# A change to a kernel

A Trainium2 kernel in Tile for eight cores. Each change is traced through the code before it is run; then its result is given, and at the end why.

## The reference

~~~python
import numpy as np
import jax
import jax.numpy as jnp
def _softmax(x, axis=-1):
    return jax.nn.softmax(x, axis=axis)
def _gelu(x):
    return jax.nn.gelu(x, approximate=True)
def _silu(x):
    return jax.nn.silu(x)
def _sigmoid(x):
    return jax.nn.sigmoid(x)
def _layernorm(x, axis=-1, eps=1e-5):
    m = jnp.mean(x, axis=axis, keepdims=True)
    v = jnp.var(x, axis=axis, keepdims=True)
    return (x - m) / jnp.sqrt(v + eps)
def _scatter_add(tgt, idx, src, axis=0):
    return tgt.at[idx].add(src)
def _segment_sum(src, seg, n):
    return jax.ops.segment_sum(src, seg, n)
kernel_name = 'mk_adj_preln_d2_adj_512_a20f2c'
def setup_float32(seed: int = 0):
    np.random.seed(seed)
    _w = jnp.asarray
    def _rec_inputs():
        import jax
        import jax.numpy as jnp
        _gk = jax.random.key(0)
        x = -0.0002928 + 1 * jax.random.normal(jax.random.fold_in(_gk, 1), (4096, 512), jnp.float32)
        _a = jax.random.bernoulli(jax.random.fold_in(_gk, 2), 0.00390625, (4096, 4096))
        _a = jnp.logical_or(_a, jnp.swapaxes(_a, -1, -2))
        _a = jnp.logical_or(_a, jnp.eye(4096, dtype=bool))
        _af = _a.astype(jnp.float32)
        _af = _af * jax.random.uniform(jax.random.fold_in(_gk, 3), (4096, 4096), jnp.float32, 0.05, 1)
        adj = _af
        return x, adj
    x, adj = _rec_inputs()
    def _L0_gnn_setup():
        import jax, jax.numpy as jnp
        import numpy as np
        N = 8192
        D = 512
        key = jax.random.key(0)
        k_h, k_a, k_q, k_k, k_v = jax.random.split(key, 5)
        H = jax.random.normal(k_h, (N, D), dtype=jnp.float32)
        A = jax.random.uniform(k_a, (N, N), dtype=jnp.float32)
        W_Q = jax.random.uniform(k_q, (D, D), dtype=jnp.float32)
        W_K = jax.random.uniform(k_k, (D, D), dtype=jnp.float32)
        W_V = jax.random.uniform(k_v, (D, D), dtype=jnp.float32)
        return {'H': H, 'A': A, 'W_Q': W_Q, 'W_K': W_K, 'W_V': W_V}
    _L0_gnn_all = _L0_gnn_setup()
    _L0_gnn_in = {k: v for k, v in _L0_gnn_all.items() if k in ('W_Q', 'W_K', 'W_V', )}
    del _L0_gnn_all
    def _L1_gnn_setup():
        import jax, jax.numpy as jnp
        import numpy as np
        N, DIN, F, H = (4096, 512, 64, 8)
        EPS = float(np.finfo(np.float64).eps)
        key = jax.random.key(0)
        ks = jax.random.split(key, 6)
        scale_k = (6.0 / (DIN + F)) ** 0.5
        scale_a = (6.0 / (F + 1)) ** 0.5
        return {'x': jax.random.normal(ks[0], (N, DIN), jnp.float32), 'adj': jax.random.normal(ks[1], (N, N), jnp.float32), 'kernels': jax.random.uniform(ks[2], (H, DIN, F), jnp.float32, -scale_k, scale_k), 'attn_self': jax.random.uniform(ks[3], (H, F), jnp.float32, -scale_a, scale_a), 'attn_neigh': jax.random.uniform(ks[4], (H, F), jnp.float32, -scale_a, scale_a), 'biases': jnp.zeros((H, F), jnp.float32)}
    _L1_gnn_all = _L1_gnn_setup()
    _L1_gnn_in = {k: v for k, v in _L1_gnn_all.items() if k in ('kernels', 'attn_self', 'attn_neigh', 'biases', )}
    del _L1_gnn_all
    return {
        "x": x,
        "adj": adj,
        "L0_gnn_W_Q": _L0_gnn_in["W_Q"],
        "L0_gnn_W_K": _L0_gnn_in["W_K"],
        "L0_gnn_W_V": _L0_gnn_in["W_V"],
        "L1_gnn_kernels": _L1_gnn_in["kernels"],
        "L1_gnn_attn_self": _L1_gnn_in["attn_self"],
        "L1_gnn_attn_neigh": _L1_gnn_in["attn_neigh"],
        "L1_gnn_biases": _L1_gnn_in["biases"],
    }
def reference_float32(x, adj, L0_gnn_W_Q, L0_gnn_W_K, L0_gnn_W_V, L1_gnn_kernels, L1_gnn_attn_self, L1_gnn_attn_neigh, L1_gnn_biases):
    import jax
    import jax.numpy as jnp
    def _L0_gnn_ref(H, A, W_Q, W_K, W_V):
        import jax, jax.numpy as jnp
        import numpy as np
        N = 8192
        D = 512
        scale = 1.0 / jnp.sqrt(jnp.asarray(H.shape[1], dtype=H.dtype))
        HQ = H @ W_Q
        HK = H @ W_K
        scores = jnp.einsum('nd,md->nm', HQ, HK)
        scores = scores * A * scale
        attn = jax.nn.softmax(scores, axis=1)
        return attn @ (H @ W_V)
    def _L1_gnn_ref(x, adj, kernels, attn_self, attn_neigh, biases):
        import jax, jax.numpy as jnp
        import numpy as np
        N, DIN, F, H = (4096, 512, 64, 8)
        EPS = float(np.finfo(np.float64).eps)
        mask = (adj > 0).astype(x.dtype)
        outs = []
        for h in range(kernels.shape[0]):
            feats = x @ kernels[h]
            a_s = feats @ attn_self[h]
            a_n = feats @ attn_neigh[h]
            diff = a_s[:, None] - a_n[None, :]
            dense = jnp.exp(-(diff * diff)) * mask
            dense = dense / (dense.sum(axis=1, keepdims=True) + EPS)
            outs.append(dense @ feats + biases[h])
        out = jnp.concatenate(outs, axis=-1)
        return jax.nn.relu(out)
    h = jnp.maximum(_layernorm(x, axis=-1), 0.0)
    x = x + _L0_gnn_ref(h, adj, L0_gnn_W_Q, L0_gnn_W_K, L0_gnn_W_V)
    h = jnp.maximum(_layernorm(x, axis=-1), 0.0)
    x = x + _L1_gnn_ref(h, adj, L1_gnn_kernels, L1_gnn_attn_self, L1_gnn_attn_neigh, L1_gnn_biases)
    return x
_drawn_inputs = setup_float32
def setup_float32(seed=0):
    import zlib
    import numpy as np
    out = dict(_drawn_inputs(seed))
    spreads = {'L1_gnn_biases': (0.0, 0.8)}
    factors = {'L0_gnn_W_Q': 8.0,
     'L0_gnn_W_K': 7.871,
     'L1_gnn_kernels': 8.0,
     'L1_gnn_attn_self': 8.0,
     'L1_gnn_attn_neigh': 8.0}
    for name, (base, spread) in spreads.items():
        noise = np.random.default_rng([zlib.crc32(name.encode()), seed]).standard_normal(out[name].shape)
        drawn = base * np.exp(spread * noise) if base else spread * noise
        out[name] = jnp.asarray(drawn.astype(out[name].dtype))
    for name, factor in factors.items():
        out[name] = (out[name] * factor).astype(out[name].dtype)
    return out
def setup_inputs():
    return {k: jnp.asarray(v).astype(jnp.bfloat16) for k, v in setup_float32(0).items()}
def reference(**inputs):
    out = reference_float32(**{k: v.astype(jnp.float32) for k, v in inputs.items()})
    return jax.tree.map(lambda v: v.astype(jnp.bfloat16), out)
~~~

## The kernel

This version passes the check below.

~~~python
import math
import concourse.bass as bass
import concourse.tile as tile
from concourse import mybir
from concourse.masks import make_identity
F32 = mybir.dt.float32
BF = mybir.dt.bfloat16
I16 = mybir.dt.int16
AF = mybir.ActivationFunctionType
OP = mybir.AluOpType
AX = mybir.AxisListType
PSUM = bass.MemoryType.PSUM
N, D, H, F = 4096, 512, 8, 64
R = 512
NT = 4
MT = 32
W65 = F + 1
FE = H * W65
PW = FE + 128
GROUPS = [list(range(8))]
LN_EPS = 1e-5
EPS = float(2.0**-52)
C_ERF = 4.0 / math.sqrt(math.pi)
def input_shard_spec():
    return {"x": (("core_a", "core_b", "hbm"), None), "adj": (("core_a", "core_b", "hbm"), None)}
def kernel(tc, ins, outs):
    nc = tc.nc
    x, adj = ins["x"], ins["adj"]
    wq, wk, wv = ins["L0_gnn_W_Q"], ins["L0_gnn_W_K"], ins["L0_gnn_W_V"]
    kern, a_self, a_neigh, bias = (
        ins["L1_gnn_kernels"], ins["L1_gnn_attn_self"], ins["L1_gnn_attn_neigh"], ins["L1_gnn_biases"],
    )
    out = outs[0]
    GATHER = "R p f -> S p R f"
    ENG = {mybir.EngineType.PE, mybir.EngineType.Activation, mybir.EngineType.DVE}
    PB = 8 * PW * 2
    HB = 24 * 1024
    EB = HB + 32 * 1024
    NB = EB + 16 * 1024
    GB = NB + 32 * 1024
    MB = GB + 4096
    BANK = 2048
    EH = 4
    with (
        tc.tile_pool(name="keep", bufs=1) as keep,
        tc.tile_pool(name="keep_a", bufs=1) as keep_a,
        tc.tile_pool(name="wk0", bufs=2) as wk0,
        tc.tile_pool(name="ps", bufs=1, space=PSUM) as ps,
    ):
        order = tc.manual_schedule(engines=ENG)
        order.__enter__()
        xl = [keep.tile([128, D], BF, name=f"xl{t}") for t in range(NT)]
        for t in range(NT):
            (nc.sync, nc.scalar)[t % 2].dma_start(out=xl[t][:], in_=x[t * 128:(t + 1) * 128, :])
        identb = keep.tile([128, 128], BF, name="identb")
        identf = keep.tile([128, 128], F32, name="identf")
        eps_t = keep.tile([128, 2], F32, name="eps_t")
        mhalf = keep.tile([128, 2], F32, name="mhalf")
        nc.vector.memset(eps_t[:], LN_EPS)
        nc.vector.memset(mhalf[:], -0.5)
        zeros = keep_a.tile([128, 512], BF, name="zeros", offset=MB + 8192)
        nc.vector.memset(zeros[:], 0.0)
        make_identity(nc, identf[:])
        nc.vector.tensor_copy(identb[:], identf[:])
        wq_s = keep_a.tile([128, 4, D], BF, name="wq_s", offset=0)
        wk_s = keep_a.tile([128, 4, D], BF, name="wk_s", offset=4096)
        wkT = keep_a.tile([128, 4, D], BF, name="wkT", offset=8192)
        hqT = keep_a.tile([128, 4, R], BF, name="hqT", offset=12288)
        hTl = keep_a.tile([128, 4, 4, 128], BF, name="hTl", offset=16384)
        hl = keep_a.tile([128, 4, D], BF, name="hl", offset=20480)
        hTp = [keep_a.tile([128, 8, 4, 128], BF, name=f"hTp{c}", offset=HB + c * 8192) for c in range(NT)]
        hnp = [keep_a.tile([128, 8, D], BF, name=f"hnp{c}", offset=NB + c * 8192) for c in range(NT)]
        gT = keep_a.tile([128, 4, R], BF, name="gT", offset=GB)
        x2 = keep.tile([128, NT, D], F32, name="x2")
        pays = [keep.tile([128, PW], BF, name=f"pay{t}") for t in range(NT)]
        biasb = keep.tile([128, H * F], BF, name="biasb")
        idx = keep.tile([128, 1], F32, name="idx")
        idn = keep.tile([128, 1], F32, name="idn")
        hidx = keep.tile([128, H], F32, name="hidx")
        selS = keep.tile([128, H], F32, name="selS")
        selN = keep.tile([128, H], F32, name="selN")
        cS = keep.tile([128, 1], F32, name="cS")
        cN = keep.tile([128, 1], F32, name="cN")
        split = keep.tile([96, R], BF, name="split")
        kcat = keep.tile([128, 4, H, F], BF, name="kcat")
        w96 = keep.tile([128, 4, 96], F32, name="w96")
        wv_s = keep.tile([128, 4, D], BF, name="wv_s")
        def ln_scalars(*batches):
            outs_ = []
            for srcs in batches:
                n = len(srcs)
                st = wk0.tile([128, n, 6], F32, name="st")
                mv = wk0.tile([128, n, 2], F32, name="mv")
                rs = wk0.tile([128, n], F32, name="rs")
                ve = wk0.tile([128, n], F32, name="ve")
                nm = wk0.tile([128, n], F32, name="nm")
                for i, src in enumerate(srcs):
                    nc.vector.bn_stats(st[:, i, :], src)
                    nc.vector.bn_aggr(mv[:, i, :], st[:, i, :])
                nc.gpsimd.tensor_tensor(ve[:], mv[:, :, 1], eps_t[:, 0:n], op=OP.add)
                nc.gpsimd.tensor_tensor(rs[:], ve[:], mhalf[:, 0:n], op=OP.pow)
                if n == 1:
                    nc.gpsimd.tensor_scalar(nm[:], mv[:, :, 0], rs[:, 0:1], -1.0, op0=OP.mult, op1=OP.mult)
                outs_.append((n, mv, rs, nm))
            for n, mv, rs, nm in outs_:
                if n > 1:
                    nc.vector.scalar_tensor_tensor(nm[:], mv[:, :, 0], -1.0, rs[:], op0=OP.mult, op1=OP.mult)
            return [(rs[:, i:i + 1], nm[:, i:i + 1]) for n, mv, rs, nm in outs_ for i in range(n)]
        def weave(order, **gens):
            for ch in order.replace(" ", ""):
                if ch == "c":
                    with tc.high_priority():
                        next(gens[ch], None)
                else:
                    next(gens[ch], None)
        def pt_tile():
            return ps.tile([128, 8, 128], BF, name="pt", bufs=2, offset=0)
        nc.sync.dma_start(out=wk_s[:], in_=wk[:, :].rearrange("(k p) d -> p k d", p=128))
        nc.sync.dma_start(out=wq_s[:], in_=wq[:, :].rearrange("(k p) d -> p k d", p=128))
        def load_adj(t):
            adjs.append(wk0.tile([128, N], BF, name="adjt", bufs=2))
            nc.sync.dma_start(out=adjs[t][:], in_=adj[t * 128:(t + 1) * 128, :])
        att = keep_a.tile([128, 2, H * F], BF, name="att", offset=MB)
        adjs = [wk0.tile([128, N], BF, name="adjt", bufs=2)]
        nc.sync.dma_start(out=adjs[0][:], in_=adj[0:128, :])
        def wk_tr(d):
            pt = pt_tile()
            for i in range(4):
                nc.tensor.transpose(pt[:, i, :], wk_s[:, i, d * 128:(d + 1) * 128], identb[:])
            nc.scalar.copy(wkT[:, d, :], pt[:, 0:4, :].rearrange("p a b -> p (a b)"))
        for k in range(4):
            nc.sync.dma_start(
                out=kcat[:, k, :, :], in_=kern[:, k * 128:(k + 1) * 128, :].rearrange("h p f -> p h f"))
        for i, a in enumerate((a_self, a_neigh)):
            nc.sync.dma_start(
                out=att[:, i, :], in_=a[:, :].flatten().unsqueeze(0).to_broadcast([128, H * F]))
        def warm(n):
            pw = ps.tile([128, 512], F32, name="warm", offset=7 * BANK)
            for _ in range(n):
                nc.tensor.matmul(pw[:], zeros[:, 0:128], zeros[:], start=True, stop=True)
        warm(13)
        lns = ln_scalars([xl[0][:], xl[1][:]], [xl[2][:], xl[3][:]])
        for t in range(NT):
            rs, nm = lns[t]
            nc.scalar.activation(hl[:, t, :], xl[t][:], AF.Relu, bias=nm, scale=rs)
        for t in range(NT):
            pt = pt_tile()
            for k in range(4):
                nc.tensor.transpose(pt[:, k, :], hl[:, t, k * 128:(k + 1) * 128], identb[:])
            nc.vector.tensor_copy(hTl[:, t, :, :], pt[:, 0:4, :])
            warm(1)
        with tc.collective(
            replica_groups=GROUPS, shared_outs=[a[:] for a in (*hTp, *hnp)], sems=8) as cc:
            for c in range(NT):
                cc.remote_dma_broadcast_einops(
                    hTp[c][:].rearrange("p r k n -> p r (k n)"), hTl[:, c, :, :].rearrange("p k n -> p (k n)"),
                    remote_sem=cc.sems[c], repeat=GATHER)
            for c in range(NT):
                cc.remote_dma_broadcast_einops(hnp[c][:], hl[:, c, :], remote_sem=cc.sems[4 + c], repeat=GATHER)
            for c in range(NT):
                cc.wait_inc(cc.sems[c], 16, acquire=[hTp[c][:]])
            for c in range(NT):
                cc.wait_inc(cc.sems[4 + c], 16, acquire=[hnp[c][:]])
        def prep():
            nc.gpsimd.iota(
                idx[:], pattern=[[0, 1]], base=0, channel_multiplier=1, allow_small_or_imprecise_dtypes=True)
            nc.gpsimd.iota(
                hidx[:], pattern=[[1, H]], base=0, channel_multiplier=0, allow_small_or_imprecise_dtypes=True)
            for b in (32, 64):
                nc.vector.tensor_scalar(idx[b:b + 32, :], idx[b:b + 32, :], float(-b), None, op0=OP.add)
            nc.vector.tensor_scalar(idn[:], idx[:], -8.0, None, op0=OP.add)
            nc.vector.tensor_scalar(selS[:], hidx[:], idx[:, 0:1], None, op0=OP.is_equal)
            nc.vector.tensor_scalar(selN[:], hidx[:], idn[:, 0:1], None, op0=OP.is_equal)
            nc.vector.tensor_reduce(cS[:], selS[:], axis=AX.X, op=OP.add)
            nc.vector.tensor_reduce(cN[:], selN[:], axis=AX.X, op=OP.add, negate=True)
            nc.gpsimd.memset(w96[:], 0.0)
            yield
            for k in range(4):
                for i in range(2):
                    pr = keep_a.tile([128, H, F], F32, name="pr", offset=MB + 2048, bufs=2)
                    nc.gpsimd.tensor_tensor(
                        pr[:], kcat[:, k, :, :], att[:, i, :].rearrange("p (h f) -> p h f", f=F), op=OP.mult)
                    nc.vector.tensor_reduce(w96[:, k, i * 8:i * 8 + 8], pr[:], axis=AX.X, op=OP.add)
                nc.gpsimd.tensor_copy(w96[:, k, 32:48], w96[:, k, 0:16])
                nc.gpsimd.tensor_copy(w96[:, k, 64:80], w96[:, k, 0:16])
                yield
            for t in range(NT):
                nc.gpsimd.memset(pays[t][:, 0:FE], 1.0)
                nc.gpsimd.memset(pays[t][:, FE:], 0.0)
        def proj(w, src, dst, between=None):
            for d in range(4):
                pu = ps.tile([128, R], F32, name="pu", bufs=2, offset=2 * BANK)
                for k in range(4):
                    nc.tensor.matmul(pu[:], w[:, k, d * 128:(d + 1) * 128], src(k), start=k == 0, stop=k == 3)
                if d % 2 == 0:
                    nc.vector.tensor_copy(dst[:, d, :], pu[:])
                else:
                    last = nc.scalar.copy(dst[:, d, :], pu[:])
                if between is not None:
                    between(d)
            return last
        pg = prep()
        next(pg)
        gate = proj(wq_s, lambda k: hTl[:, :, k, :], hqT, wk_tr)
        with tc.issue_after(gate.ins):
            adjs.append(wk0.tile([128, N], BF, name="adjt", bufs=2))
            nc.scalar.dma_start(out=adjs[1][:], in_=adj[128:256, :])
            nc.scalar.dma_start(out=wv_s[:], in_=wv[:, :].rearrange("(k p) d -> p k d", p=128))
            nc.scalar.dma_start(
                out=biasb[:], in_=bias[:, :].flatten().unsqueeze(0).to_broadcast([128, H * F]))
        proj(wkT, lambda k: hqT[:, k, :], gT)
        maskT = keep_a.tile([128, MT, R], BF, name="maskT", offset=MB)
        def masks(t):
            av = adjs[t][:].rearrange("p (r q) -> p r q", r=8)
            lo, hi = av[:, 0:4, :], av[:, 4:8, :]
            nc.vector.tensor_scalar(lo, lo, 0.0, None, op0=OP.is_gt)
            nc.vector.tensor_scalar(hi, hi, 0.0, 16.0, op0=OP.is_gt, op1=OP.mult)
            yield
            nc.vector.tensor_tensor(lo, lo, hi, op=OP.add)
            yield
            nc.vector.tensor_scalar(av[:, 2:4, :], av[:, 2:4, :], 4.0, None, op0=OP.mult)
            nc.vector.tensor_tensor(av[:, 0:2, :], av[:, 0:2, :], av[:, 2:4, :], op=OP.add)
            nc.vector.tensor_scalar(av[:, 1, :], av[:, 1, :], 2.0, None, op0=OP.mult)
            nc.vector.tensor_tensor(av[:, 0, :], av[:, 0, :], av[:, 1, :], op=OP.add)
            yield
            pt = pt_tile()
            for c in range(4):
                nc.tensor.transpose(pt[:, c, :], av[:, 0, c * 128:(c + 1) * 128], identb[:])
            packed = wk0.tile([128, 4, 128], I16, name="packed", bufs=1)
            nc.vector.tensor_copy(packed[:], pt[:, 0:4, :])
            yield
            mv = maskT[:].bitcast(I16).rearrange("p (c r) n -> p r c n", r=8)
            for r in range(8):
                nc.vector.tensor_scalar(
                    mv[:, r, :, t * 128:(t + 1) * 128], packed[:], 14 - r, 0x4000,
                    op0=OP.logical_shift_left, op1=OP.bitwise_and)
                if r in (3, 7):
                    yield
        scale = 1.0 / math.sqrt(D)
        st_ = {}
        def scores(t):
            sas = []
            mx = wk0.tile([128, 4], F32, name="mx")
            nmx = wk0.tile([128, 1], F32, name="nmx")
            sm = wk0.tile([128, 4], F32, name="sm")
            av = adjs[t][:].rearrange("p (r c n) -> p c r n", r=8, c=NT)
            st_[t] = (sas, nmx, sm, [])
            for c in range(4):
                pss = ps.tile([128, 8, 128], F32, name="pss", bufs=2, offset=4 * BANK)
                for hh in range(2):
                    for k in range(4):
                        nc.tensor.matmul(
                            pss[:, hh * 4:(hh + 1) * 4, :], gT[:, k, t * 128:(t + 1) * 128],
                            hTp[c][:, hh * 4:(hh + 1) * 4, k, :], start=k == 0, stop=k == 3)
                sa = keep_a.tile([128, 8, 128], F32, name="sa", bufs=4, offset=EB)
                sas.append(sa)
                nc.vector.tensor_tensor_reduce(
                    sa[:], pss[:], av[:, c, :, :], scale, -3.0e38, OP.mult, OP.max, mx[:, c:c + 1])
                if c == 3:
                    nc.vector.tensor_reduce(nmx[:], mx[:], axis=AX.X, op=OP.max, negate=True)
                yield
        def exp(t, c):
            sas, nmx, sm, p = st_[t]
            pc = wk0.tile([128, 8, 128], BF, name="p", bufs=4)
            p.append(pc)
            nc.scalar.activation(
                pc[:], sas[c][:], AF.Exp, bias=nmx[:, 0:1], scale=1.0, accum_out=sm[:, c:c + 1])
        def attend(t, nxt):
            p = st_[t][3]
            pu = ps.tile([128, D], F32, name="pU", offset=3 * BANK)
            st_[t] += (pu,)
            pTs = []
            def tr(c):
                pt = pt_tile()
                for r in range(8):
                    nc.tensor.transpose(pt[:, r, :], p[c][:, r, :], identb[:])
                pT = wk0.tile([128, 8, 128], BF, name="pT", bufs=3)
                nc.scalar.copy(pT[:], pt[:])
                pTs.append(pT)
            def mm(c):
                for r in range(8):
                    nc.tensor.matmul(
                        pu[:], pTs[c][:, r, :], hnp[c][:, r, :], start=c + r == 0, stop=c == 3 and r == 7)
            for c in range(5):
                if c < 4:
                    tr(c)
                    yield
                    if nxt is not None and c > 0:
                        exp(nxt, c - 1)
                if c > 0:
                    mm(c - 1)
                    yield
            if nxt is not None:
                exp(nxt, 3)
        def chain(t):
            sm, pu = st_[t][2], st_[t][4]
            rsm = wk0.tile([128, 1], F32, name="rsm")
            nc.vector.tensor_reduce(rsm[:], sm[:], axis=AX.X, op=OP.add)
            nc.vector.reciprocal(rsm[:], rsm[:])
            u = keep_a.tile([128, D], BF, name="u", offset=20736)
            nc.vector.tensor_scalar(u[:], pu[:], rsm[:, 0:1], None, op0=OP.mult)
            yield
            pt = pt_tile()
            for k in range(4):
                nc.tensor.transpose(pt[:, k, :], u[:, k * 128:(k + 1) * 128], identb[:])
            uT = keep_a.tile([128, 4, 128], BF, name="uT", offset=21760)
            nc.scalar.copy(uT[:], pt[:, 0:4, :])
            yield
            po = ps.tile([128, D], F32, name="po", offset=2 * BANK)
            for k in range(4):
                nc.tensor.matmul(po[:], uT[:, k, :], wv_s[:, k, :], start=k == 0, stop=k == 3)
            nc.vector.tensor_tensor(x2[:, t, :], po[:], xl[t][:], op=OP.add)
            ((rs, nm),) = ln_scalars([x2[:, t, :]])
            yield
            h2 = wk0.tile([128, D], F32, name="h2", bufs=1)
            nc.scalar.activation(h2[:], x2[:, t, :], AF.Relu, bias=nm, scale=rs)
            yield
            ptf = ps.tile([128, 4, 128], F32, name="ptf", offset=2 * BANK)
            for k in range(4):
                nc.tensor.transpose(ptf[:, k, :], h2[:, k * 128:(k + 1) * 128], identf[:])
            h2Tf = wk0.tile([128, 4, 128], F32, name="h2Tf", bufs=1)
            h2Tb = keep_a.tile([128, 4, 128], BF, name="h2Tb", offset=22784)
            nc.vector.tensor_copy(h2Tf[:], ptf[:])
            nc.scalar.copy(h2Tb[:], h2Tf[:])
            yield
            pa = ps.tile([96, 128], F32, name="pt", bufs=2, offset=0)
            for k in range(4):
                nc.tensor.matmul(pa[:], w96[:, k, :], h2Tf[:, k, :], start=k == 0, stop=k == 3)
            pf = ps.tile([128, D], F32, name="pf", offset=2 * BANK)
            for k in range(4):
                nc.tensor.matmul(
                    pf[:], h2Tb[:, k, :], kcat[:, k, :, :].rearrange("p h f -> p (h f)"),
                    start=k == 0, stop=k == 3)
            nc.scalar.copy(
                pays[t][:, 0:FE].rearrange("p (h w) -> p h w", w=W65)[:, :, 0:F],
                pf[:].rearrange("p (h f) -> p h f", f=F))
            sl = slice(t * 128, (t + 1) * 128)
            sp = split[:, sl]
            r1 = wk0.tile([96, 128], F32, name="r1", bufs=1)
            mid = wk0.tile([96, 128], BF, name="mid", bufs=1)
            nc.vector.tensor_copy(sp, pa[:])
            nc.vector.tensor_tensor(r1[:], pa[:], sp, op=OP.subtract)
            nc.vector.tensor_copy(mid[:], r1[:])
            nc.vector.tensor_copy(split[32:64, sl], mid[32:64, :])
            nc.vector.tensor_tensor(split[64:96, sl], r1[64:96, :], mid[64:96, :], op=OP.subtract)
            nc.vector.tensor_scalar(
                pays[t][0:96, FE:], sp, cN[0:96, 0:1], cS[0:96, 0:1], op0=OP.mult, op1=OP.add)
            yield
        pieces = [((0, 1), 0, 4), ((2, 3), 0, 4), ((4, 5), 0, 4), ((6,), 0, 4), ((7,), 0, 3), ((7,), 3, 1)]
        full = [(g, min(3, MT - g), 0, NT) for g in range(0, MT, 3)]
        late = [(0, 12, 3, 1), (12, 12, 3, 1), (24, 3, 0, NT), (27, 3, 0, NT), (30, 2, 0, NT)]
        first = [(g, 4, 0, 2) for g in range(0, 16, 4)]
        second = [(0, 8, 2, 1), (8, 8, 2, 1)] + [(g, 2, 0, 3) for g in range(16, 24, 2)]
        early = [
            [(h, *g) for h in (0, 1) for g in first] + [(h, *g) for h in range(2, EH) for g in first],
            [(h, *g) for h in range(2, EH) for g in second] + [(h, *g) for h in (0, 1) for g in second],
        ]
        accs, rsels = {}, {}
        stage, pend, fresh, nz = [], [], set(), [0]
        def rsel_for(h, lo, hi):
            if h not in rsels:
                rsels[h] = keep_a.tile([96, R], BF, name="rsel", bufs=4, offset=EB + 12288)
            nc.vector.tensor_scalar(
                rsels[h][:, lo:hi], split[:, lo:hi], selS[0:96, h:h + 1], selN[0:96, h:h + 1],
                op0=OP.mult, op1=OP.add)
        def group_z(h, j0, n, t0, nt, one_bank, last):
            w = nt * 128
            e = keep_a.tile([128, 3 * R], BF, name="e", bufs=3, offset=HB + 2 * PB)
            ev = e[:, 0:n * w].rearrange("p (n w) -> p n w", w=w)
            if one_bank:
                sub = 512 // w
                for i in range(0, n, sub):
                    k = min(sub, n - i)
                    z = ps.tile([128, 512], F32, name="ze", bufs=3, offset=4 * BANK)
                    for q in range(k):
                        j = j0 + i + q
                        nc.tensor.matmul(
                            z[:, q * w:(q + 1) * w], payall[j // 8][0:96, j % 8, FE:],
                            rsels[h][:, t0 * 128:t0 * 128 + w], start=True, stop=True)
                    nc.scalar.activation(
                        e[:, i * w:(i + k) * w], z[:, 0:k * w], AF.Derivative_Erf)
            else:
                z = ps.tile([128, 3 * 512], F32, name=f"z{nz[0] % 2}", offset=(4 * BANK, 0)[nz[0] % 2])
                nz[0] += 1
                zv = z[:, 0:n * w].rearrange("p (n w) -> p n w", w=w)
                zs = [z[:, i * w:(i + 1) * w] for i in range(n)]
                for i in range(n):
                    j = j0 + i
                    nc.tensor.matmul(
                        zs[i], payall[j // 8][0:96, j % 8, FE:], rsels[h][:, t0 * 128:t0 * 128 + w],
                        start=True, stop=True)
                nc.scalar.activation(ev, zv, AF.Derivative_Erf)
            stage.append((h, j0, n, t0, nt, ev, last))
        def group_mask():
            h, j0, n, t0, nt, ev, last = stage.pop(0)
            w = nt * 128
            m = keep_a.tile([128, 3 * R], BF, name="m", bufs=4, offset=EB)
            mv = m[:, 0:n * w].rearrange("p (n w) -> p n w", w=w)
            nc.vector.tensor_tensor(mv, ev, maskT[:, j0:j0 + n, t0 * 128:t0 * 128 + w], op=OP.mult)
            pend.append((h, j0, n, t0, nt, mv, last))
        def acc_of(h, t):
            if h < 2:
                bank, n, slot = (7, 6, h * 3 + t) if t < 3 else (3, 2, h)
            elif h < EH and not part:
                bank, n, slot = 3, 6, (h - 2) * 3 + t
            else:
                bank, n, slot = (3, 7)[h % 2], NT, t
            if bank not in accs:
                accs[bank] = ps.tile([128, n, W65], F32, name=f"acc{bank}", offset=bank * BANK)
                fresh.add(bank)
            return bank, accs[bank], slot
        def group_main():
            h, j0, n, t0, nt, mv, last = pend.pop(0)
            for i in range(n):
                j = j0 + i
                for q in range(nt):
                    bank, acc, slot = acc_of(h, t0 + q)
                    nc.tensor.matmul(
                        acc[:, slot, :], mv[:, i, q * 128:(q + 1) * 128],
                        payall[j // 8][:, j % 8, h * W65:(h + 1) * W65],
                        start=bank in fresh, stop=last is not None and i == n - 1, skip_group_check=True)
                    fresh.discard(bank)
            return None if last is None else (h, last)
        def flush(keep_n):
            while len(stage) > min(1, keep_n):
                group_mask()
            while len(pend) > max(keep_n - 1, 0):
                done = group_main()
                if done is not None:
                    fin.append(finish(*done))
            for f in list(fin):
                if next(f, 1) or keep_n == 0:
                    for _ in f:
                        pass
                    fin.remove(f)
        def finish(h, i):
            heads, p0, pn = pieces[i]
            pe = p0 + pn
            hs = slice(h * F, (h + 1) * F)
            if h < 2:
                segs = [(accs[7][:, h * 3:h * 3 + 3, :], 0, 3), (accs[3][:, h:h + 1, :], 3, 1)]
                if h == 1:
                    accs.clear()
            else:
                bank = (3, 7)[h % 2]
                acc = accs[bank]
                if pe == NT:
                    accs.pop(bank)
                segs = [(acc[:, p0:pe, :], p0, pn)]
            rush = h == 1 or h == H - 1
            if not rush:
                yield 0
            if 2 <= h < EH:
                total = keep_a.tile([128, NT, W65], F32, name="total", offset=22784)
                nc.vector.tensor_tensor(
                    total[:, 0:3, :], acc[:, 0:3, :], part[0][:, (h - 2) * 3:(h - 1) * 3, :], op=OP.add)
                nc.vector.tensor_copy(total[:, 3, :], acc[:, 3, :])
                segs = [(total[:], 0, NT)]
                yield 0
            den = wk0.tile([128, NT], F32, name="den")
            y = keep_a.tile([128, NT, F], F32, name="y", bufs=2, offset=20736)
            dst = mine[i][:, :, heads.index(h), :]
            for a, t, n in segs:
                nc.vector.tensor_scalar(den[:, t:t + n], a[:, :, F], EPS * C_ERF, None, op0=OP.add)
            nc.vector.reciprocal(den[:, p0:pe], den[:, p0:pe])
            if not rush:
                yield 0
            if pn == 1:
                nc.vector.scalar_tensor_tensor(
                    y[:, p0, :], acc[:, p0, 0:F], den[:, p0:pe], biasb[:, hs], op0=OP.mult, op1=OP.add)
            else:
                for a, t, n in segs:
                    nc.vector.tensor_tensor(
                        y[:, t:t + n, :], a[:, :, 0:F], den[:, t:t + n].unsqueeze(2).to_broadcast([128, n, F]),
                        op=OP.mult)
                if h < H - 1:
                    yield 0
                nc.vector.tensor_tensor(
                    y[:, p0:pe, :], y[:, p0:pe, :], biasb[:, hs].unsqueeze(1).to_broadcast([128, pn, F]), op=OP.add)
                if h < H - 1:
                    yield 0
            nc.vector.scalar_tensor_tensor(
                dst, y[:, p0:pe, :], 0.0, x2[:, p0:pe, hs], op0=OP.max, op1=OP.add)
            if h == heads[-1]:
                ship(i)
        s0, s1, s2, s3 = (scores(t) for t in range(4))
        m0, m1, m2, m3 = (masks(t) for t in range(4))
        a0, a1, a2, a3 = attend(0, 1), attend(1, 2), attend(2, 3), attend(3, None)
        c0, c1, c2, c3 = (chain(t) for t in range(4))
        weave("sspspsp", s=s0, p=pg)
        for c in range(4):
            exp(0, c)
        weave("sspmsmp", s=s1, m=m0, p=pg)
        weave("ttstmttm", t=a0, s=s1, m=m0)
        load_adj(2)
        weave("tmtmnttn", t=a0, m=m0, n=m1)
        order.__exit__(None, None, None)
        weave("cscscsttcs", s=s2, c=c0, t=a1)
        weave("tnctnt", t=a1, c=c0, n=m1)
        load_adj(3)
        weave("tncttntt", t=a1, c=c0, n=m1)
        weave("cscscsttcs", s=s3, c=c1, t=a2)
        payall = [
            keep_a.tile([128, 8, PW], BF, name=f"payall{t}", offset=(0, PB, HB, HB + PB)[t]) for t in range(NT)]
        with tc.collective(
            replica_groups=GROUPS, shared_outs=[a[:] for a in payall], sems=4) as cc:
            def send(t):
                cc.remote_dma_broadcast_einops(payall[t][:], pays[t][:], remote_sem=cc.sems[t], repeat=GATHER)
            def recv(t):
                cc.wait_inc(cc.sems[t], 16, acquire=[payall[t][:]])
            send(0)
            weave("tcmtmtcmtmtmtmtt", t=a2, c=c1, m=m2)
            dummy = wk0.tile([128, 1], F32, name="dummy")
            nc.scalar.activation(dummy[:], st_[3][2][:, 0:1], AF.Derivative_Erf)
            send(1)
            recv(0)
            recv(1)
            fin, part = [], []
            def early_groups():
                for lo, hi, groups in ((0, 256, early[0]), (256, 384, early[1])):
                    for h in range(EH):
                        rsel_for(h, lo, hi)
                    for g in groups:
                        group_z(*g, True, None)
                        flush(3)
                        if groups is early[1] and g[0] < 2 and not part and all(q[0] < 2 for q in stage + pend):
                            sums = keep.tile([128, 6, W65], F32, name="sums")
                            nc.vector.tensor_copy(sums[:], accs.pop(3)[:])
                            part.append(sums)
                        yield
            eg = early_groups()
            weave("cttneectneectnteeecteneeectteeeecee", t=a3, c=c2, n=m3, e=eg)
            send(2)
            recv(2)
            weave("cncnenceeeceeceec", c=c3, n=m3, e=eg)
            for _ in eg:
                pass
            for g in (s0, s1, s2, s3, c0, c1, c2, c3, a0, a1, a2, a3, m0, m1, m2, m3, pg):
                assert not list(g)
            order = tc.manual_schedule(engines=ENG)
            order.__enter__()
            send(3)
            recv(3)
        sizes = [1024 * pn * len(g) for g, p0, pn in pieces]
        every_at = [sum(sizes[:i]) for i in range(len(pieces))]
        every = [
            keep_a.tile([128, 8, pn * len(g) * F], BF, name=f"every{i}", offset=NB + every_at[i])
            for i, (g, p0, pn) in enumerate(pieces)]
        mine = [
            keep_a.tile([128, pn, len(g), F], BF, name=f"mine{i}", offset=GB + every_at[i] // 8)
            for i, (g, p0, pn) in enumerate(pieces)]
        with tc.collective(
            replica_groups=GROUPS, shared_outs=[a[:] for a in every], sems=len(pieces)) as cc:
            def ship(i):
                cc.remote_dma_broadcast_einops(
                    every[i][:], mine[i][:].rearrange("p t h f -> p (t h f)"), remote_sem=cc.sems[i], repeat=GATHER)
            for h in range(EH):
                rsel_for(h, 384, 512)
            work = [(0, g) for g in late[0:2]] + [(1, g) for g in late[0:2]]
            work += [(0, g) for g in late[2:]] + [(1, g) for g in late[2:]]
            work += [(h, g) for h in range(2, EH) for g in late]
            work += [(h, g) for h in range(EH, H - 1) for g in full]
            work += [(H - 1, (g, n, 0, 2)) for g, n in ((0, 6), (6, 6), (12, 5), (17, 5), (22, 5), (27, 5))]
            work += [(H - 1, (g, n, 2, 1)) for g, n in ((0, 11), (11, 11), (22, 10))]
            work += [(H - 1, (g, n, 3, 1)) for g, n in ((0, 11), (11, 11), (22, 6), (28, 4))]
            for q, (h, g) in enumerate(work):
                if g[0] == 24 and EH - 2 < h < H - 1 and h + 1 not in rsels:
                    rsel_for(h + 1, 0, R)
                last = None
                if g[0] + g[1] == MT:
                    last = next((
                        i for i, (heads, p0, pn) in enumerate(pieces)
                        if h in heads and p0 + pn == g[2] + g[3]), None)
                group_z(h, *g, False, last)
                flush(2 if (h, g[2]) == (H - 1, 3) else 3)
            flush(0)
            for i, (g, p0, pn) in enumerate(pieces):
                cc.wait_inc(cc.sems[i], 16, acquire=[every[i][:]])
                cols = out[:, g[0] * F:(g[-1] + 1) * F].rearrange("(r t p) d -> p r t d", r=8, p=128)
                src = every[i][:].rearrange("p r (t d) -> p r t d", t=pn)
                if pn == NT:
                    nc.sync.dma_start(
                        out=cols.rearrange("p r t d -> p (r t) d"), in_=src.rearrange("p r t d -> p (r t) d"))
                else:
                    for q in range(pn):
                        nc.sync.dma_start(out=cols[:, :, p0 + q, :], in_=src[:, :, q, :])
        order.__exit__(None, None, None)
~~~

## The check

Each version is built for the chip and then run in the instruction-level simulator with its race detector on. The run must end, and the outputs must be finite and agree with the reference within bounds. A version can fail by a data race, a semaphore race, a deadlock, NaN or inf, wrong values, a read of memory that it has not written, or a refusal by the build. The simulator fills memory that was never written with NaN and refuses most reads of bytes that still belong to an earlier tile. Tile gives a tile its slot at its first write; tiles of one tag take their slots in the order in which the code first writes them, while other ready work may be reordered; a deadlock over slots is found when the kernel is built.

## Change 1, to the kernel above

~~~diff
--- before.py
+++ after.py
@@ -69,7 +69,7 @@
         hTl = keep_a.tile([128, 4, 4, 128], BF, name="hTl", offset=16384)
         hl = keep_a.tile([128, 4, D], BF, name="hl", offset=20480)
         hTp = [keep_a.tile([128, 8, 4, 128], BF, name=f"hTp{c}", offset=HB + c * 8192) for c in range(NT)]
-        hnp = [keep_a.tile([128, 8, D], BF, name=f"hnp{c}", offset=NB + c * 8192) for c in range(NT)]
+        hvp = [keep_a.tile([128, 8, D], BF, name=f"hvp{c}", offset=NB + c * 8192) for c in range(NT)]
         gT = keep_a.tile([128, 4, R], BF, name="gT", offset=GB)
         x2 = keep.tile([128, NT, D], F32, name="x2")
         pays = [keep.tile([128, PW], BF, name=f"pay{t}") for t in range(NT)]
@@ -120,6 +120,7 @@
         def load_adj(t):
             adjs.append(wk0.tile([128, N], BF, name="adjt", bufs=2))
             nc.sync.dma_start(out=adjs[t][:], in_=adj[t * 128:(t + 1) * 128, :])
+        nc.sync.dma_start(out=wv_s[:], in_=wv[:, :].rearrange("(k p) d -> p k d", p=128))
         att = keep_a.tile([128, 2, H * F], BF, name="att", offset=MB)
         adjs = [wk0.tile([128, N], BF, name="adjt", bufs=2)]
         nc.sync.dma_start(out=adjs[0][:], in_=adj[0:128, :])
@@ -149,18 +150,15 @@
                 nc.tensor.transpose(pt[:, k, :], hl[:, t, k * 128:(k + 1) * 128], identb[:])
             nc.vector.tensor_copy(hTl[:, t, :, :], pt[:, 0:4, :])
             warm(1)
-        with tc.collective(
-            replica_groups=GROUPS, shared_outs=[a[:] for a in (*hTp, *hnp)], sems=8) as cc:
-            for c in range(NT):
-                cc.remote_dma_broadcast_einops(
-                    hTp[c][:].rearrange("p r k n -> p r (k n)"), hTl[:, c, :, :].rearrange("p k n -> p (k n)"),
-                    remote_sem=cc.sems[c], repeat=GATHER)
-            for c in range(NT):
-                cc.remote_dma_broadcast_einops(hnp[c][:], hl[:, c, :], remote_sem=cc.sems[4 + c], repeat=GATHER)
-            for c in range(NT):
-                cc.wait_inc(cc.sems[c], 16, acquire=[hTp[c][:]])
-            for c in range(NT):
-                cc.wait_inc(cc.sems[4 + c], 16, acquire=[hnp[c][:]])
+        gather_cm = tc.collective(
+            replica_groups=GROUPS, shared_outs=[a[:] for a in (*hTp, *hvp)], sems=8)
+        gather = gather_cm.__enter__()
+        for c in range(NT):
+            gather.remote_dma_broadcast_einops(
+                hTp[c][:].rearrange("p r k n -> p r (k n)"), hTl[:, c, :, :].rearrange("p k n -> p (k n)"),
+                remote_sem=gather.sems[c], repeat=GATHER)
+        for c in range(NT):
+            gather.wait_inc(gather.sems[c], 16, acquire=[hTp[c][:]])
         def prep():
             nc.gpsimd.iota(
                 idx[:], pattern=[[0, 1]], base=0, channel_multiplier=1, allow_small_or_imprecise_dtypes=True)
@@ -205,7 +203,6 @@
         with tc.issue_after(gate.ins):
             adjs.append(wk0.tile([128, N], BF, name="adjt", bufs=2))
             nc.scalar.dma_start(out=adjs[1][:], in_=adj[128:256, :])
-            nc.scalar.dma_start(out=wv_s[:], in_=wv[:, :].rearrange("(k p) d -> p k d", p=128))
             nc.scalar.dma_start(
                 out=biasb[:], in_=bias[:, :].flatten().unsqueeze(0).to_broadcast([128, H * F]))
         proj(wkT, lambda k: hqT[:, k, :], gT)
@@ -280,7 +277,7 @@
             def mm(c):
                 for r in range(8):
                     nc.tensor.matmul(
-                        pu[:], pTs[c][:, r, :], hnp[c][:, r, :], start=c + r == 0, stop=c == 3 and r == 7)
+                        pu[:], pTs[c][:, r, :], hvp[c][:, r, :], start=c + r == 0, stop=c == 3 and r == 7)
             for c in range(5):
                 if c < 4:
                     tr(c)
@@ -297,19 +294,8 @@
             rsm = wk0.tile([128, 1], F32, name="rsm")
             nc.vector.tensor_reduce(rsm[:], sm[:], axis=AX.X, op=OP.add)
             nc.vector.reciprocal(rsm[:], rsm[:])
-            u = keep_a.tile([128, D], BF, name="u", offset=20736)
-            nc.vector.tensor_scalar(u[:], pu[:], rsm[:, 0:1], None, op0=OP.mult)
-            yield
-            pt = pt_tile()
-            for k in range(4):
-                nc.tensor.transpose(pt[:, k, :], u[:, k * 128:(k + 1) * 128], identb[:])
-            uT = keep_a.tile([128, 4, 128], BF, name="uT", offset=21760)
-            nc.scalar.copy(uT[:], pt[:, 0:4, :])
-            yield
-            po = ps.tile([128, D], F32, name="po", offset=2 * BANK)
-            for k in range(4):
-                nc.tensor.matmul(po[:], uT[:, k, :], wv_s[:, k, :], start=k == 0, stop=k == 3)
-            nc.vector.tensor_tensor(x2[:, t, :], po[:], xl[t][:], op=OP.add)
+            nc.vector.scalar_tensor_tensor(
+                x2[:, t, :], pu[:], rsm[:, 0:1], x2[:, t, :], op0=OP.mult, op1=OP.add)
             ((rs, nm),) = ln_scalars([x2[:, t, :]])
             yield
             h2 = wk0.tile([128, D], F32, name="h2", bufs=1)
@@ -487,7 +473,29 @@
         m0, m1, m2, m3 = (masks(t) for t in range(4))
         a0, a1, a2, a3 = attend(0, 1), attend(1, 2), attend(2, 3), attend(3, None)
         c0, c1, c2, c3 = (chain(t) for t in range(4))
-        weave("sspspsp", s=s0, p=pg)
+        hvl = keep_a.tile([128, 4, D], BF, name="hvl", offset=20480)
+        alpha = keep_a.tile([128, 128], BF, name="alpha", offset=MB + 9216)
+        nc.gpsimd.memset(alpha[:], 0.4)
+        shift = keep_a.tile([128, D], F32, name="shift", offset=MB + 10240)
+        def values():
+            pu = ps.tile([128, D], F32, name="pu", bufs=2, offset=2 * BANK)
+            for k in range(4):
+                nc.tensor.matmul(pu[:], alpha[:], wv_s[:, k, :], start=k == 0, stop=k == 3)
+            nc.scalar.copy(shift[:], pu[:])
+            for t in range(NT):
+                nc.gpsimd.tensor_tensor(x2[:, t, :], xl[t][:], shift[:], op=OP.add)
+            for t in range(NT):
+                pu = ps.tile([128, D], F32, name="pu", bufs=2, offset=2 * BANK)
+                for k in range(4):
+                    nc.tensor.matmul(pu[:], hTl[:, t, k, :], wv_s[:, k, :], start=k == 0, stop=k == 3)
+                nc.vector.tensor_tensor(hvl[:, t, :], pu[:], shift[:], op=OP.subtract)
+                gather.remote_dma_broadcast_einops(
+                    hvp[t][:], hvl[:, t, :], remote_sem=gather.sems[4 + t], repeat=GATHER)
+                yield
+        weave("vsvspvspvsp", s=s0, p=pg, v=(vg := values()))
+        for c in range(NT):
+            gather.wait_inc(gather.sems[4 + c], 16, acquire=[hvp[c][:]])
+        gather_cm.__exit__(None, None, None)
         for c in range(4):
             exp(0, c)
         weave("sspmsmp", s=s1, m=m0, p=pg)
@@ -495,11 +503,11 @@
         load_adj(2)
         weave("tmtmnttn", t=a0, m=m0, n=m1)
         order.__exit__(None, None, None)
-        weave("cscscsttcs", s=s2, c=c0, t=a1)
+        weave("csscstts", s=s2, c=c0, t=a1)
         weave("tnctnt", t=a1, c=c0, n=m1)
         load_adj(3)
         weave("tncttntt", t=a1, c=c0, n=m1)
-        weave("cscscsttcs", s=s3, c=c1, t=a2)
+        weave("csscstts", s=s3, c=c1, t=a2)
         payall = [
             keep_a.tile([128, 8, PW], BF, name=f"payall{t}", offset=(0, PB, HB, HB + PB)[t]) for t in range(NT)]
         with tc.collective(
@@ -529,10 +537,10 @@
                             part.append(sums)
                         yield
             eg = early_groups()
-            weave("cttneectneectnteeecteneeectteeeecee", t=a3, c=c2, n=m3, e=eg)
+            weave("cttneetneectnteeecteneeecttee", t=a3, c=c2, n=m3, e=eg)
             send(2)
             recv(2)
-            weave("cncnenceeeceeceec", c=c3, n=m3, e=eg)
+            weave("cneneeceeceec", c=c3, n=m3, e=eg)
             for _ in eg:
                 pass
             for g in (s0, s1, s2, s3, c0, c1, c2, c3, a0, a1, a2, a3, m0, m1, m2, m3, pg):
~~~

### Trace

1. The diff, in order.
- `hnp` becomes `hvp`: same shape, same offset `NB + c * 8192`.
- `wv_s` load moves from the scalar queue (after `gate`) to the sync queue, ahead of `adjs[0]`.
- The first collective is entered by hand. Its four `hTp` sends and waits stay; the four second sends and waits move later. `sems=8` is kept.
- `mm` reads `hvp`.
- `chain` loses `u`, `uT`, `po` and two yields; one `scalar_tensor_tensor` updates `x2` in place.
- New tiles: `hvl` (20480), `alpha` (MB+9216), `shift` (MB+10240). New generator `values`, using tag `pu` in banks 2 and 3.
- Weave strings for scores, chains and early groups are shortened.

2. Is the algebra still the reference? `alpha` is [128,128] of about 0.4, so the first four matmuls give 0.4 times the column sums of W_V, identical in every row. `hvl = hTl·wv_s - shift`, and `x2 = xl + shift`. In `chain`, `pu*rsm + x2` gives the attention-weighted mean of (hv - shift), plus shift, plus x. Softmax weights sum to one up to bf16 rounding of `p`, and the same stored `shift` is used on both sides, so it cancels. `hTl[:, t, k, :]` has features on partitions and nodes in columns, hence rows of `pu` are nodes of tile t. `hvp[c][:, r, :]` pairs with `pTs[c][:, r, :]` exactly as `hnp` did. The formula holds.

3. Do the new bytes collide? `hvl` covers 20480 to 24576, the bytes of `hl`. `hl` is now read only by the PE transposes into `hTl`; `values` reads `hTl`, so every read of `hl` precedes the first write of `hvl`. `zeros` is MB+8192 to MB+9216, `alpha` MB+9216 to MB+9472, `shift` MB+10240 to MB+12288. `att` and the two `pr` slots end at MB+6144. All are disjoint from each other.

4. `maskT` covers MB to MB+32768, so it lies over `alpha` and `shift`. Its `tile()` call comes first; does it own the bytes? The slot is taken at the first write. That is the fifth step of `masks(0)`: two steps in `"sspmsmp"`, two in `"ttstmttm"`, the fifth in `"tmtmnttn"`. The last read of `shift` on VectorE is in the fourth `v`, earlier in the manual order of the same engine, and it and the Pool reads are dependencies of the release. No read of foreign bytes.

5. Later users of the `hvl` bytes: `payall1` spans 10368 to 20736, `h2Tb` 22784 to 23808, then `y` and `total`. They come after the four sends, their waits and the exit of `gather_cm`. `hTl` (to 20480) is last read by `values`, also before. The accesses go through tiles whose releases depend on the accessors, the sends included.

6. Semaphores. Send c goes to `sems[c]` for `hTp`; `values` sends slice t on `sems[4 + t]` with t = 0, 1, 2, 3. Each semaphore has one send and one `wait_inc(..., 16)`, the same values as before. The string `"vsvspvspvsp"` has four `v`, and each resumption issues its send before its yield, so all four sends stand before the first of the four `hvp` waits. No wait precedes its own send in the code. Does a remaining wait feed one of the sends? A send needs `hvl`, which needs PE, ScalarE (`shift`) and VectorE; none of those reads `hvp`, whose first reader is `mm(0)` of `a0`, after the waits. No cycle between cores appears. The context stays open across compute, as the `payall` context also does.

7. Manual-order engines on the first trip: PE runs the four `alpha` matmuls, then t = 0, and waits for ScalarE's copy into `shift` only through the slots of `pu`, first at t = 1; VectorE subtracts. Scores uses banks 4 to 7, `pt` banks 0 and 1, so `pu` in banks 2 and 3 meets only `proj`'s earlier tiles of the same tag, and later `pU` in bank 3 after `values` is over. Five `pu` tiles rotate through two slots; each is drained by ScalarE or VectorE before its slot is reused. The Pool adds to `x2` need `shift` alone. No circular wait.

8. Operands. The subtract takes one PSUM input and one SBUF input on VectorE, writing bf16 to SBUF. The Trainium skill's PSUM page allows at most one PSUM tensor input for VectorE; `pu` is the only one, in the subtract and in `chain` alike. The Pool adds read `xl` and `shift`, both in SBUF, which respects its ban from PSUM. The in-place `x2` operand has identical input and output patterns, at one element per position. Each slice of `x2` has been written by Pool before `chain(t)` reads it, and `bn_stats` follows.

9. Weave counts. `prep` still receives three plus two resumptions after `next(pg)`. `chain` now yields four times: after the statistics, `h2`, `h2Tb` and the payload. c0 gets 2+1+1, c1 gets 2+2, c2 four in `"cttneetneectnteeecteneeecttee"`, c3 four in `"cneneeceeceec"`. s2 and s3 get four each in `"csscstts"`. a3 gets eight `t`; m3 gets 4+2 = 6, its full number of yields. The closing `assert not list(g)` therefore finds nothing. `send(0)`, `send(1)`, `send(2)` and `send(3)` each come after the four steps of their chain.

10. Early groups. Do they outrun their inputs? The first string has 13 `e`, all within the 16 groups of `early[0]` (t = 0 and 1, j below 16, `payall0` and `payall1`). `early[1]` begins at the 17th, in the second string, after all of c2 and `recv(2)`. `flush(3)` holds back three groups, so ten main groups are issued before `c3` first reads `pU`; groups nine and ten write `acc3` in bank 3, which `pU` still holds. Is that a slot deadlock? The reading of `pU` by c3 depends on a3's matmuls and `sm`, never on `acc3`, and this section lies outside the manual schedule, so the chain's work can go ahead. The wait is one-way.

11. Bank 2 and the row of small tiles: `po` is gone, leaving `ptf` then `pf` in bank 2 in each chain. `rs` and `nm` are read one step after they are written, with two slots. `u`'s removal frees bytes only.

12. Accuracy. hv is near 102 uncentred; centring leaves a spread of about 7.6, where a bf16 step is near 2^-5. The rms rounding is about 0.01, against roughly 0.005 already caused by bf16 `hl`. The second layer's exp(-diff²) is sensitive, since its projections are scaled, so some row weights shift more than before. Its contribution of order 10 sits beside a residual near 102, so the output error remains modest; the bounds themselves are left out. This is the one open matter.

13. Weighing: no race, cycle, foreign read or illegal operand was found. The riskiest new access is `maskT` over `shift`, closed by the release of `shift`, which depends on all its accessors; the fourth `v` stands before the fifth mask step. The bf16 rounding of `hvl` leaves some doubt of wrong values. The forecast is that the version passes.

Verdict before the run: it passes the check (chance of passing: 82 in 100).

### Result

The version passed the check.

## Why change 1 passed

A near version gave wrong values:

~~~text
AssertionError: relative error 2.333238e-02 > 2e-2
assert 0.02333237561024171 < 0.02
~~~

From that version to this one:

~~~diff
--- before.py
+++ after.py
@@ -296,5 +296,5 @@
             nc.vector.reciprocal(rsm[:], rsm[:])
             nc.vector.scalar_tensor_tensor(
-                x2[:, t, :], pu[:], rsm[:, 0:1], xl[t][:], op0=OP.mult, op1=OP.add)
+                x2[:, t, :], pu[:], rsm[:, 0:1], x2[:, t, :], op0=OP.mult, op1=OP.add)
             ((rs, nm),) = ln_scalars([x2[:, t, :]])
             yield
@@ -475,10 +475,19 @@
         c0, c1, c2, c3 = (chain(t) for t in range(4))
         hvl = keep_a.tile([128, 4, D], BF, name="hvl", offset=20480)
+        alpha = keep_a.tile([128, 128], BF, name="alpha", offset=MB + 9216)
+        nc.gpsimd.memset(alpha[:], 0.4)
+        shift = keep_a.tile([128, D], F32, name="shift", offset=MB + 10240)
         def values():
+            pu = ps.tile([128, D], F32, name="pu", bufs=2, offset=2 * BANK)
+            for k in range(4):
+                nc.tensor.matmul(pu[:], alpha[:], wv_s[:, k, :], start=k == 0, stop=k == 3)
+            nc.scalar.copy(shift[:], pu[:])
+            for t in range(NT):
+                nc.gpsimd.tensor_tensor(x2[:, t, :], xl[t][:], shift[:], op=OP.add)
             for t in range(NT):
                 pu = ps.tile([128, D], F32, name="pu", bufs=2, offset=2 * BANK)
                 for k in range(4):
                     nc.tensor.matmul(pu[:], hTl[:, t, k, :], wv_s[:, k, :], start=k == 0, stop=k == 3)
-                nc.scalar.copy(hvl[:, t, :], pu[:])
+                nc.vector.tensor_tensor(hvl[:, t, :], pu[:], shift[:], op=OP.subtract)
                 gather.remote_dma_broadcast_einops(
                     hvp[t][:], hvl[:, t, :], remote_sem=gather.sems[4 + t], repeat=GATHER)
~~~

The place most easily broken is the bf16 rounding of the new value matrix. `hTl` holds a ReLU of normalised rows, mean about 0.4, and W_V is drawn uniform on 0 to 1, so H·W_V lies near 0.4·256 = 102. `hvl` is bf16, and between 64 and 128 a bf16 step is 0.5.

The near version copied that raw product with `nc.scalar.copy(hvl[:, t, :], pu[:])` and failed with relative error 2.333238e-02 against 2e-2. The passing version writes `nc.vector.tensor_tensor(hvl[:, t, :], pu[:], shift[:], op=OP.subtract)`: the subtraction is done before rounding, leaving a spread of about 4, because the first layernorm nearly fixes each row's ReLU mean; a typical step there is 2^-6 to 2^-5.

The mean returns in fp32, through `x2[:, t, :]` preset to `xl + shift`. Because attention weights sum to one up to the bf16 rounding of `p`, the same stored `shift` cancels to that accuracy whatever the constant 0.4 is.

The likely path of the error: the second layernorm removes the row mean, and the spread it divides by is about 4.7, so a rounding error of 0.14 becomes about 3% of a normalised unit before the scaled second layer and its `exp(-diff²)`; the centred rounding is about 0.15%. The individual contributions are not run. The deciding rule comes from the code and the message.

On a chip. No chip run of this version is shown, and a pass in the simulator leaves that open.

The trace in hindsight. The forecast was right. Steps 2 and 12 decided it: cancellation of `shift` up to the rounding of `p`, and rounding after centring.

Step 12's "roughly 0.005 already caused by bf16 `hl`" is low; rounding the drawn ReLU values and summing 512 terms gives about 0.015 for a row. Its "spread of about 7.6" is high: it treats the ReLU values of a row as independent, but each row is normalised first, which holds the row's ReLU mean near 0.4 and leaves about sqrt(512·0.34/12 + 1.4), or 4. It left the error bound open; the message prints 2e-2, and the pass settles that doubt. It did not divide by the layernorm spread.

Step 7's "meets only `proj`'s earlier tiles of the same tag, and later `pU`" is false: `ptf`, `pf`, `z1` and `acc3` use banks 2 or 3 later. Its "need `shift` alone" is false too: the adds also read `xl[t]`.

Step 13 named `maskT` over `shift` as the riskiest access and kept the rounding as its doubt of wrong values; the rounding is where the near version broke.

To carry over. When a reassociated matmul puts a product with a large common offset into bf16, compare the bf16 step at that offset with the spread a later layernorm keeps. Check that the offset is subtracted before the rounding and restored in fp32.
